# A change to a kernel

A Trainium2 kernel in raw Bass. Each change is traced through the code before it is run; then its result is given, and at the end why.

## The inputs

From the reference program:

~~~python
kernel_name = 'mk_adaln_d1_jaxref_r4_9c84b6'
~~~

The reference program's inputs, by name, type and shape:

~~~text
L0_attn_X: float32 [4, 512, 512]
L0_attn_W_in: float32 [1536, 512]
L0_attn_b_in: float32 [1536]
L0_attn_W_out: float32 [512, 512]
L0_attn_b_out: float32 [512]
L0_ffn_gate_w: float32 [64, 512]
L0_ffn_gu_w: float32 [64, 256, 512]
L0_ffn_dp_w: float32 [64, 512, 128]
L0_ffn_sh_gate_w: float32 [128, 512]
L0_ffn_sh_up_w: float32 [128, 512]
L0_ffn_sh_down_w: float32 [512, 128]
L0_ffn_sh_gate1_w: float32 [1, 512]
L0_c: float32 [4, 512]
L0_wmod: float32 [512, 3072]
~~~

## The kernel

This version passes the check below. Parts that the changes do not touch are left out, as marked.

~~~python
from contextlib import ExitStack
import numpy as np
import concourse.bass as bass
from concourse import mybir
ALU = mybir.AluOpType
ACT = mybir.ActivationFunctionType
F32 = mybir.dt.float32
BF16 = mybir.dt.bfloat16
I32 = mybir.dt.int32
U32 = mybir.dt.uint32
P = 128
BATCH = 4
SEQ = 512
D = 512
KC = D // P
TPB = SEQ // P
TOKENS = BATCH * SEQ
TILES = TOKENS // P
ROT = D // 2
HALF = ROT // 2
EXPERTS = 64
TOPK = 8
INNER = 128
EV = EXPERTS + 1
GU = 2 * INNER
WROW = KC * GU + D
WSLOTS = 4
SLOT_COLS = TOKENS // P
PAD_ID = TOKENS
ROWS = TOKENS + P
EXPERT_TILES = TOKENS * TOPK // P + EXPERTS
PLAN = EXPERT_TILES + 8
ROUND = 8
AHEAD = 5
YBUFS = 4
ROUNDS = EXPERT_TILES // ROUND
assert AHEAD <= ROUND == PLAN - EXPERT_TILES
DUMMY_COL = EV * SLOT_COLS
NMOD = 6
LN_EPS = 1e-5
NEG = -3.0e38
C_ID, C_TRI, C_TRI65, C_IOTA, C_FLAT = 0, 128, 256, 256 + EV, 256 + EV + EXPERTS
C_TOK = C_FLAT + PLAN
CONSTS = C_TOK + TILES
class Tally:
    def __init__(self, sem, start=0):
        self.sem, self.start, self.n = sem, start, 0
    def mark(self, ins):
        ins.then_inc(self.sem, 1)
        self.n += 1
        return self.start + self.n
def build(nc, x_in, w_in, b_col, b_row, w_out, b_out, gates, experts, c_t, w_mod, tables, rope_rows,
          rope_cols, out):
    slots = nc.dram_tensor("slot_table", [P * EXPERTS * SLOT_COLS, 2], I32)
    h2_rows = nc.dram_tensor("h2_rows", [ROWS, D], F32)
    acc = [nc.dram_tensor(f"ffn_sum{i}", [ROWS, D], F32) for i in range(2)]
    mod_rows = nc.dram_tensor("mod_rows", [BATCH, NMOD * D], F32)
    ctx = ExitStack()
    with ctx:
        def sb(name, shape, dt=F32):
            return ctx.enter_context(nc.sbuf_tensor(name, shape, dt))
        def sem(name):
            return ctx.enter_context(nc.semaphore(name))
# ... lines 64 to 86 left out
        xn = sb("xn", [P, TPB, D])
        h2 = sb("h2", [P, TPB, D])
        h2T = sb("h2T", [P, KC, SEQ])
        rows_a = sb("rows_a", [P, 3, D])
        rows_b = sb("rows_b", [P, 2, D])
        rows_g = sb("rows_g", [P, BATCH, D])
        gate_w = sb("gate_w", [P, KC, EV])
# ... lines 94 to 154 left out
        rounds_i = sb("rounds_i", [1, 1], I32)
        xg = [a[:, i, :] for a in (xn, h2) for i in range(TPB)]
        ids = [sb(f"ids{i}", [P, 2], I32) for i in range(ROUND)]
        xT = [h2T[:, i, :].rearrange("p (k t) -> p k t", k=KC) for i in range(4)]
# ... lines 159 to 162 left out
        sum_b = [front[:, TILES * D:].rearrange("p (g d) -> p g d", g=b_front)[:, g, :] if g < b_front else
                 wqkv[:, (g - b_front) * D:(g - b_front + 1) * D] for g in range(TILES)]
        modr = [h2[0:BATCH, 0:3, :], h2T[0:BATCH, 0:3, :]]
        bout_r = h2[0:BATCH, 3, :]
        first = [h2T[0:BATCH, 3, :], shared_inter[0:BATCH, :]]
        mod_t = [shared_w[0:BATCH, i * D:(i + 1) * D] for i in range(3)]
        bank = [ctx.enter_context(nc.psum_tensor(f"bank{i}", [P, 512], F32)) for i in range(8)]
# ... lines 170 to 180 left out
        s_rows_a = sem("s_rows_a")
        s_rows_b = sem("s_rows_b")
        s_rows_g = sem("s_rows_g")
        s_zero = sem("s_zero")
# ... lines 185 to 207 left out
        s_pres = sem("s_pres")
        s_res = sem("s_res")
        s_tpA = sem("s_tpA")
        s_hT = sem("s_hT")
# ... lines 212 to 220 left out
        s_as = sem("s_as")
        s_woa = sem("s_woa")
        s_o = sem("s_o")
        s_or = sem("s_or")
        s_mv2 = sem("s_mv2")
        s_xn2 = sem("s_xn2")
        s_h2m = sem("s_h2m")
        s_shw = sem("s_shw")
        s_shg = sem("s_shg")
# ... lines 230 to 233 left out
        s_shx = sem("s_shx")
        s_h2 = sem("s_h2")
        s_tpC = sem("s_tpC")
        s_h2T = sem("s_h2T")
        s_g = sem("s_g")
# ... lines 239 to 251 left out
        s_plan = sem("s_plan")
        s_w = sem("s_w")
        s_xg = [sem(f"s_xg{i}") for i in range(ROUND)]
        s_ids = sem("s_ids")
        s_T = sem("s_T")
        s_xT = sem("s_xT")
        s_G = sem("s_G")
        s_sl = sem("s_sl")
        s_in = sem("s_in")
        s_I = sem("s_I")
        s_iT = sem("s_iT")
        s_d = sem("s_d")
        s_y = sem("s_y")
        s_sc = [sem("s_sc0"), sem("s_sc1")]
        s_fl = [sem(f"s_fl{i}") for i in range(TILES // 2)]
        s_fs = sem("s_fs")
        s_fm = sem("s_fm")
        s_fo = sem("s_fo")
        s_out = sem("s_out")
        x_view = x_in.rearrange("(b i p) d -> b p i d", i=TPB, p=P)
        out_view = out.rearrange("(g p) d -> p g d", p=P)
        x_tiles = x[:, :].rearrange("p (g d) -> p g d", g=TILES)
        h2_view = h2_rows[0:TOKENS, :].rearrange("(b i p) d -> b p i d", i=TPB, p=P)
        acc_view = [a[0:TOKENS, :].rearrange("(g p) d -> p g d", p=P) for a in acc]
        ex_view = experts
        def x_at(g):
            return x[:, bass.ds(g * D, D)]
        def mod_row(m, b):
            return mod_rows[b, m * D:(m + 1) * D].unsqueeze(0).to_broadcast([P, D])
        def apart(eng):
            eng.nop(nofuse=True)
        def rounds_used(eng):
            return eng.value_load(rounds_i[0:1, 0:1], min_val=0, max_val=ROUNDS - 1) + 1
        block = ctx.enter_context(nc.Block())
        @block.sync
        def _(sp):
            sp.dma_start(cT[:, :], c_t).then_inc(s_small, 16)
            sp.dma_start(bqc[:, :], b_col).then_inc(s_small, 16)
            sp.dma_start(bout_r, b_out.to_broadcast([BATCH, D])).then_inc(s_small, 16)
            def load_wmod(m):
                sp.dma_start(wmod[m], w_mod[:, :, m * D:(m + 1) * D]).then_inc(s_wmod[m], 16)
            load_wmod(0)
            load_wmod(1)
            sp.dma_start(x_tiles[:, 0:TPB, :], x_view[0]).then_inc(s_x0, 16)
            sp.dma_start(const[:, :], tables).then_inc(s_const, 16)
            load_wmod(2)
            sp.dma_start(win[:, :, D:3 * D], w_in[:, :, D:3 * D]).then_inc(s_win[1], 16)
            sp.dma_start(bias_kv[:, :, :], b_row.unsqueeze(0).to_broadcast([P, 2, D])).then_inc(s_att, 16)
            sp.dma_start(kcos[:, :, :], rope_rows[0]).then_inc(s_att, 16)
            sp.dma_start(ksin[:, :, :], rope_rows[1]).then_inc(s_att, 16)
            sp.dma_start(win[:, :, 0:D], w_in[:, :, 0:D]).then_inc(s_win[0], 16)
            sp.dma_start(qcos[:, :], rope_cols[0]).then_inc(s_late, 16)
            sp.dma_start(qsin[:, :], rope_cols[1]).then_inc(s_late, 16)
            sp.dma_start(wo[:, :, :], w_out).then_inc(s_late, 16)
            sp.dma_start(gate_w[:, :, :], gates).then_inc(s_late, 16)
            def load_rows_a(b):
                for m in range(3):
                    sp.dma_start(rows_a[:, m, :], mod_row(m, b)).then_inc(s_rows_a, 16)
            def load_rows_b(b):
                for m in range(2):
                    sp.dma_start(rows_b[:, m, :], mod_row(3 + m, b)).then_inc(s_rows_b, 16)
            def store_rows(half):
                sp.wait_ge(s_modr, half + 1)
                sp.dma_start(mod_rows[:, :].rearrange("b (m d) -> b m d", m=NMOD)[:, 3 * half:3 * half + 3, :],
                             modr[half]).then_inc(s_modw, 16)
                sp.wait_ge(s_modw, 16 * (half + 1))
            store_rows(0)
            load_rows_a(0)
            sp.dma_start(x_tiles[:, TPB:2 * TPB, :], x_view[1]).then_inc(s_x1, 16)
            for m in range(3, NMOD):
                load_wmod(m)
            for b in range(2, BATCH):
                sp.dma_start(x_tiles[:, b * TPB:(b + 1) * TPB, :], x_view[b]).then_inc(s_xrest, 16)
            store_rows(1)
            load_rows_b(0)
            for b in range(BATCH):
                sp.dma_start(rows_g[:, b, :], mod_row(5, b)).then_inc(s_rows_g, 16)
            sp.dma_start(shared_w[:, :], experts[0]).then_inc(s_shw, 16)
            sp.wait_ge(s_fill, 2)
            sp.dma_start(slots[:, :].rearrange("(p c) w -> p c w", p=P), tbl[:, 0:EXPERTS * SLOT_COLS, :]).then_inc(s_prefill, 16)
            sp.dma_start(h2_rows[TOKENS:ROWS, :], zrow[:, :]).then_inc(s_zero, 16)
            for a in acc:
                sp.dma_start(a[:, :].rearrange("(g p) d -> p g d", p=P),
                             zrow[:, :].unsqueeze(1).to_broadcast([P, ROWS // P, D])).then_inc(s_zero, 16)
            for b in range(BATCH):
                if b + 1 < BATCH:
                    sp.wait_ge(s_woa, KC * (b + 1))
                    sp.wait_ge(s_res, TPB * (b + 1))
                    load_rows_a(b + 1)
                sp.wait_ge(s_h2, TPB * (b + 1))
                sp.dma_start(h2_view[b], h2[:, :, :]).then_inc(s_h2w, 16)
                if b + 1 < BATCH:
                    load_rows_b(b + 1)
            def load_w(e):
                slot = (e & (WSLOTS - 1)) * WROW
                sp.dma_start(wqkv[:, bass.ds(slot, WROW)], ex_view[bass.ds(e, 1)].rearrange("o p w -> (o p) w")).then_inc(s_w, 16)
            for e in range(1, WSLOTS + 1):
                if e > 1:
                    sp.wait_ge(s_w, 16 * (e - 1))
                load_w(e)
            for done in s_scat:
                sp.wait_ge(done, 16 * TOPK * TILES // 2)
            for i in range(4):
                n = EXPERTS * SLOT_COLS // 4
                sp.dma_start(tbl[:, SLOT_COLS + i * n:SLOT_COLS + (i + 1) * n, :],
                             slots[:, :].rearrange("(p c) w -> p c w", p=P)[:, i * n:(i + 1) * n, :]).then_inc(s_tbl[i], 16)
            sp.wait_ge(s_plan, 2)
            with sp.Fori(WSLOTS + 1, EV) as e:
                done = sp.value_load(cum_i[0:1, bass.ds(e - WSLOTS, 1)], min_val=1, max_val=EXPERT_TILES)
                sp.wait_ge(s_d, done)
                apart(sp)
                sp.wait_ge(s_w, 16 * e - 16)
                apart(sp)
                load_w(e)
            sp.wait_ge(s_w, 16 * EXPERTS)
            used = rounds_used(sp)
            for added in s_sc:
                sp.wait_ge(added, used * (16 * ROUND // 2))
            apart(sp)
            for g in range(0, TILES, 2):
# ... lines 372 to 380 left out
        def _(pool):
            pool.memset(tbl[:, :, :], 0).then_inc(s_pres, 1)
            pool.memset(zrow[:, :], 0.0).then_inc(s_fill, 1)
            pool.wait_ge(s_pres, 1)
            pool.iota(tbl[:, :, 0], pattern=[[0, DUMMY_COL + 1]], base=PAD_ID, channel_multiplier=1).then_inc(s_fill, 1)
            PRES = 2 * TPB
            def residual(b):
                t = Tally(s_pres, PRES * b + 1)
                for i in range(TPB):
                    g = x_at(b * TPB + i)
                    pool.wait_ge(s_rows_a, 48 * (b + 1))
                    pool.wait_ge(s_xn, TPB * b + i + 1)
                    if i:
                        pool.wait_ge(s_res, TPB * b + i)
                    elif not (isinstance(b, int) and b == 0):
                        pool.wait_ge(s_res, TPB * b)
                    apart(pool)
                    a = t.mark(pool.tensor_tensor(pool_t, xn[:, i, :], rows_a[:, 1, :], ALU.mult))
                    c = t.mark(pool.tensor_tensor(g, g, rows_a[:, 2, :], ALU.add))
                    pool.wait_ge(s_pres, c)
                    apart(pool)
                    pool.tensor_tensor(g, g, pool_t, ALU.add).then_inc(s_res, 1)
            def scatter(b):
                for i in range(TPB):
                    pool.wait_ge(s_place, 2 * (b + 1 + (i if b == BATCH - 1 else 0)))
                    for k in range(TOPK):
                        pool.indirect_dma_start(
                            out=slots[:, :], out_offset=bass.IndirectOffsetOnAxis(ap=place[b % 2][:, i, k:k + 1], axis=0),
                            in_=pay[b % 2][:, i, k, :], in_offset=None).then_inc(s_scat[b % 2], 16)
            residual(0)
            residual(1)
            residual(2)
            pool.wait_ge(s_prefill, 16)
            scatter(0)
            residual(3)
            for b in range(1, BATCH):
                scatter(b)
            pool.wait_ge(s_tbl[0], 16)
            pool.wait_ge(s_plan, 2)
            pool.wait_ge(s_h2w, 16 * BATCH)
            pool.wait_ge(s_tpC, KC * BATCH)
            pool.wait_ge(s_zero, 48)
            def added(r, s, back):
                return 16 * (ROUND // 2) * r + 16 * (s // 2 - back // 2 + 1)
            def gather(t, r, s):
                col = pool.value_load(plan[0:1, 0, bass.ds(t, 1)], min_val=0, max_val=DUMMY_COL)
                if not (isinstance(t, int) and t < ROUND):
                    pool.wait_ge(s_sc[s % 2], added(r, s, ROUND))
                pool.tensor_copy(ids[s][:, :], tbl[:, bass.ds(col, 1), :].rearrange("p o w -> p (o w)")).then_inc(s_ids, 1)
                pool.wait_ge(s_ids, t + 1)
                if not (isinstance(t, int) and t < ROUND):
                    pool.wait_ge(s_T, t - ROUND + 1)
                apart(pool)
                pool.indirect_dma_start(
                    out=xg[s], out_offset=None, in_=h2_rows[:, :],
                    in_offset=bass.IndirectOffsetOnAxis(ap=ids[s][:, 0:1], axis=0)).then_inc(s_xg[s], 16)
            def add_rows(t, r, s):
                pool.wait_ge(s_y, t + 1)
                if not (isinstance(t, int) and t < 2):
                    pool.wait_ge(s_sc[s % 2], added(r, s, 2))
                apart(pool)
                pool.indirect_dma_start(
                    out=acc[s % 2][:, :], out_offset=bass.IndirectOffsetOnAxis(ap=ids[s][:, 0:1], axis=0),
                    in_=yb[s % YBUFS], in_offset=None, compute_op=ALU.add).then_inc(s_sc[s % 2], 16)
            for n in range(AHEAD):
                gather(n, 0, n)
            for i in range(1, 4):
                pool.wait_ge(s_tbl[i], 16)
            def round_pool(r):
                for s in range(ROUND):
                    n = s + AHEAD
                    gather(r * ROUND + n, r + n // ROUND, n % ROUND)
                    add_rows(r * ROUND + s, r, s)
# ... lines 454 to 460 left out
            for g in range(TILES):
                pool.wait_ge(s_fl[g // 2], 32)
                pool.tensor_tensor(sum_a[:, g, :], sum_a[:, g, :], sum_b[g], ALU.add).then_inc(s_fs, 1)
        @block.scalar
        def _(sc):
            sc.wait_ge(s_small, 48)
            sc.activation(silu_c[:, :], cT[:, :], ACT.Silu).then_inc(s_silu, 1)
            def take_root(b, n):
                sc.wait_ge(s_var[n], b + 1)
                sc.activation(root[:, n, :], var[:, n, :], ACT.Sqrt).then_inc(s_root[n], 1)
            def norm1(b):
                take_root(b, 0)
                sc.wait_ge(s_mv, b + 1)
                if not (isinstance(b, int) and b == 0):
                    sc.wait_ge(s_tpA, KC * b)
                    sc.wait_ge(s_res, TPB * b)
                for i in range(TPB):
                    sc.activation(xn[:, i, :], x_at(b * TPB + i), ACT.Identity, bias=shift[:, i:i + 1],
                                  scale=rstd[:, i:i + 1]).then_inc(s_xn, 1)
            def turned_h(b):
                sc.wait_ge(s_modv, 1)
                if b:
                    sc.wait_ge(s_q, KC * b)
                for c in range(KC):
                    sc.wait_ge(s_tpA, KC * b + c + 1)
                    at = c * BATCH + b
                    sc.activation(hT[:, c, :], bank[c % 2][:, :], ACT.Identity, bias=firstc[:, at:at + 1],
                                  scale=firstc[:, KC * BATCH + at:KC * BATCH + at + 1]).then_inc(s_hT, 1)
            def key_norms(b):
                for i in range(TPB):
                    sc.wait_ge(s_kro, TPB * b + i + 1)
                    if i == 0 and b:
                        sc.wait_ge(s_rn, b)
                    if i == 0 and b >= 3:
                        sc.wait_ge(s_shi, b - 2)
                    if i or b:
                        sc.wait_ge(s_ksq, TPB * b + i)
                    sc.activation(square_junk, kb, ACT.Square, accum_out=ksq[:, i:i + 1]).then_inc(s_ksq, 1)
                take_root(b, 2)
            def take_q(b):
                if b:
                    sc.wait_ge(s_o, TPB * b)
                for c in range(KC):
                    sc.wait_ge(s_q, KC * b + c + 1)
                    sc.activation(qT[:, c, :], bank[4 + c % 2][:, :], ACT.Identity,
                                  bias=bqc[:, c:c + 1]).then_inc(s_qT, 1)
            def norm2(b):
                if b:
                    sc.wait_ge(s_h2w, 16 * b)
                take_root(b, 1)
                sc.wait_ge(s_mv2, b + 1)
                for i in range(TPB):
                    sc.activation(h2[:, i, :], x_at(b * TPB + i), ACT.Identity, bias=shift2[:, i:i + 1],
                                  scale=rstd2[:, i:i + 1]).then_inc(s_xn2, 1)
            def turned_h2(b):
                if b:
                    sc.wait_ge(s_shg, b)
                for c in range(KC):
                    sc.wait_ge(s_tpC, KC * b + c + 1)
                    at = c * BATCH + b
                    sc.activation(h2T[:, c, :], bank[c % 2][:, :], ACT.Identity, scale=secondc[:, at:at + 1],
                                  bias=secondc[:, KC * BATCH + at:KC * BATCH + at + 1]).then_inc(s_h2T, 1)
            def exponents(b):
                if b:
                    sc.wait_ge(s_place, 2 * b)
                sc.wait_ge(s_top, b + 1)
                for i in range(TPB):
                    sc.activation(etop[:, i, :], topv[:, i, :], ACT.Exp, bias=ntop[:, i:i + 1],
                                  accum_out=esum[:, i:i + 1]).then_inc(s_ex, 1)
                if b:
                    sc.wait_ge(s_gate, b)
                sc.activation(esh[:, :], logit[:, :, 0], ACT.Exp, scale=-1.0).then_inc(s_ex, 1)
            def shared_silu(b):
                sc.wait_ge(s_shg, b + 1)
                if b:
                    sc.wait_ge(s_shi, b)
                sc.wait_ge(s_ksq, TPB * min(b + 3, BATCH))
                sc.activation(shared_act[:, :], bank[2][:, :], ACT.Silu).then_inc(s_shs, 1)
            norm1(0)
            turned_h(0)
            key_norms(0)
            norm1(1)
            take_q(0)
            turned_h(1)
            key_norms(1)
            for b in range(BATCH):
                if b + 2 < BATCH:
                    norm1(b + 2)
                norm2(b)
                if b + 1 < BATCH:
                    take_q(b + 1)
                if b + 2 < BATCH:
                    turned_h(b + 2)
                    key_norms(b + 2)
                turned_h2(b)
                exponents(b)
                shared_silu(b)
            def take_x(t, s):
                sc.wait_ge(s_T, t + 1)
                if not (isinstance(t, int) and t < 4):
                    sc.wait_ge(s_G, t - 3)
                sc.activation(h2T[:, s % 4, :], bank[s % 2][:, :], ACT.Copy).then_inc(s_xT, 1)
            def silu(t, s):
                sc.wait_ge(s_G, t + 1)
                if not (isinstance(t, int) and t < 2):
                    sc.wait_ge(s_in, t - 1)
                sc.activation(act[s % 2], bank[2 + s % 2][:, 0:INNER], ACT.Silu).then_inc(s_sl, 1)
            def round_act(r):
                for s in range(ROUND):
                    take_x(r * ROUND + s + 1, s + 1)
                    silu(r * ROUND + s, s)
            take_x(0, 0)
            round_act(0)
            sc.wait_ge(s_plan, 2)
            used = rounds_used(sc)
            with sc.Fori(1, ROUNDS) as r:
                with sc.If(r < used):
                    round_act(r)
        @block.vector
        def _(ve):
            def step(t, ins):
                ve.wait_ge(t.sem, t.mark(ins))
            t0 = Tally(s_v)
            ve.memset(ones_bf[:, :], 1.0).then_inc(s_cst, 1)
            ve.memset(ones1[:, :], 1.0).then_inc(s_cst, 1)
            ve.memset(mask[:, :, 0:1], 1.0).then_inc(s_cst, 1)
            ve.memset(seen[:, TPB, :], 0.0).then_inc(s_cst, 1)
            ve.wait_ge(s_const, 16)
            ve.tensor_copy(tri_bf[:, :], const[:, C_TRI:C_TRI + P]).then_inc(s_cst, 1)
            def one_over_root(t, n, to):
                step(t, ve.reciprocal(to, root[:, n, :]))
                step(t, ve.tensor_tensor(corr[:, n, :], to, to, ALU.mult))
                step(t, ve.tensor_tensor(corr[:, n, :], corr[:, n, :], var[:, n, :], ALU.mult))
                step(t, ve.tensor_scalar(corr[:, n, :], corr[:, n, :], -0.5, 1.5, ALU.mult, ALU.add))
            def stats1(b):
                t = Tally(s_vl, (2 * TPB + 5) * b)
                if not (isinstance(b, int) and b == 0):
                    ve.wait_ge(s_xn, TPB * b)
                    ve.wait_ge(s_mv, b)
                for i in range(TPB):
                    a = t.mark(ve.bn_stats(stats[:, i, :], x_at(b * TPB + i)))
                for i in range(TPB):
                    ve.wait_ge(s_vl, a - TPB + 1 + i)
                    apart(ve)
                    c = t.mark(ve.bn_aggr(mean_var[:, i, :], stats[:, i, :]))
                ve.wait_ge(s_vl, c)
                ve.tensor_scalar(var[:, 0, :], mean_var[:, :, 1], LN_EPS, None, ALU.add).then_inc(s_var[0], 1)
                ve.wait_ge(s_root[0], b + 1)
                one_over_root(t, 0, rstd[:, :])
                step(t, ve.tensor_tensor(rstd[:, :], rstd[:, :], corr[:, 0, :], ALU.mult))
                ve.scalar_tensor_tensor(out=shift[:, :], in0=mean_var[:, :, 0], scalar=-1.0, in1=rstd[:, :],
                                        op0=ALU.mult, op1=ALU.mult).then_inc(s_mv, 1)
# ... lines 613 to 615 left out
            t0.mark(ve.tensor_copy(first[0], mod_bank[0]))
            step(t0, ve.tensor_scalar(first[1], mod_bank[1], 1.0, None, ALU.add))
            ve.nop().then_inc(s_first, 1)
            ve.wait_ge(s_modT, 1)
            ve.tensor_copy(firstc[:, :], bank[2][:, 0:2 * KC * BATCH]).then_inc(s_modv, 1)
            def away_from_zero(m, to):
                g = mod_bank[m]
                ve.wait_ge(s_mod, m + 1)
                t0.mark(ve.tensor_scalar(mod_t[0], g, 0.0, 2.0, ALU.is_ge, ALU.mult))
                step(t0, ve.tensor_scalar(mod_t[2], g, -1.0, 0.25, ALU.mult, ALU.max))
                step(t0, ve.tensor_tensor(mod_t[1], g, mod_t[2], ALU.max))
                step(t0, ve.tensor_scalar(mod_t[2], mod_t[0], -1.0, None, ALU.add))
                step(t0, ve.tensor_tensor(to, mod_t[2], mod_t[1], ALU.mult))
            away_from_zero(2, modr[0][:, 0, :])
            step(t0, ve.tensor_tensor(mod_t[0], bout_r, first[0], ALU.add))
            t0.mark(ve.tensor_tensor(modr[0][:, 1, :], modr[0][:, 0, :], first[1], ALU.mult))
            step(t0, ve.tensor_tensor(modr[0][:, 2, :], modr[0][:, 0, :], mod_t[0], ALU.mult))
            ve.nop().then_inc(s_modr, 1)
            VA = TPB * 6 + 4
            VQ = 4 + 1
            def keys_values(b):
                t = Tally(s_va, VA * b)
                for i in range(TPB):
                    ve.wait_ge(s_kv, 2 * TPB * b + 2 * i + 1)
                    if i or not (isinstance(b, int) and b == 0):
                        ve.wait_ge(s_ksq, TPB * b + i)
                        ve.wait_ge(s_kvp, TPB * b + i)
                    t.mark(ve.tensor_tensor(kb, bank[2][:, :], bias_kv[:, 0, :], ALU.add))
                    ve.wait_ge(s_va, t.start + t.n)
                    ve.nop().then_inc(s_kvr, 1)
# ... lines 646 to 648 left out
                    step(t, ve.tensor_tensor(kb[:, 0:ROT], kb[:, 0:ROT], kcos[:, i, :], ALU.mult))
                    step(t, ve.tensor_tensor(kb[:, 0:ROT], kb[:, 0:ROT], rope_t[:, 0:ROT], ALU.add))
                    ve.nop().then_inc(s_kro, 1)
                    ve.wait_ge(s_kv, 2 * TPB * b + 2 * i + 2)
                    step(t, ve.tensor_tensor(vb, bank[3][:, :], bias_kv[:, 1, :], ALU.add))
                    ve.nop().then_inc(s_kvr, 1)
                    if i == 0 and not (isinstance(b, int) and b == 0):
# ... lines 656 to 666 left out
            def rope_queries(b):
                t = Tally(s_vq, VQ * b)
                ve.wait_ge(s_qT, KC * b + 2)
                if not (isinstance(b, int) and b == 0):
                    ve.wait_ge(s_qro, 2 * b)
                t.mark(ve.tensor_tensor(rope_q[0], qT[:, 1, :], qsin[:, :], ALU.mult))
                c = t.mark(ve.tensor_tensor(rope_q[1], qT[:, 0, :], qsin[:, :], ALU.mult))
                ve.wait_ge(s_vq, c)
                t.mark(ve.tensor_tensor(qT[:, 0, :], qT[:, 0, :], qcos[:, :], ALU.mult))
                c = t.mark(ve.tensor_tensor(qT[:, 1, :], qT[:, 1, :], qcos[:, :], ALU.mult))
                ve.wait_ge(s_vq, c)
                ve.tensor_tensor(qT[:, 0, :], qT[:, 0, :], rope_q[0], ALU.subtract).then_inc(s_qro, 1)
                ve.tensor_tensor(qT[:, 1, :], qT[:, 1, :], rope_q[1], ALU.add).then_inc(s_qro, 1)
                assert t.n == VQ - 1, t.n
            def weigh_w_out(b):
                t = Tally(s_vq, VQ * b + VQ - 1)
                ve.wait_ge(s_as, b + 1)
                ve.wait_ge(s_rows_a, 48 * (b + 1))
                if not (isinstance(b, int) and b == 0):
                    ve.wait_ge(s_woa, KC * b)
                step(t, ve.tensor_copy(asum[:, :], bank[6][:, 0:KC]))
                if not (isinstance(b, int) and b == 0):
                    ve.wait_ge(s_o, TPB * b)
                for k in range(KC):
                    ve.scalar_tensor_tensor(out=woa[:, k, :], in0=wo[:, k, :], scalar=asum[:, k:k + 1],
                                            in1=rows_a[:, 0, :], op0=ALU.mult, op1=ALU.mult).then_inc(s_woa, 1)
            VD = 1 + TPB * TOPK + 6
            def read_ranks(b):
                t = Tally(s_vd, VD * b)
                if b >= 2:
                    ve.wait_ge(s_scat[b % 2], 16 * TOPK * TPB * (b // 2))
                ve.wait_ge(s_rk, TPB * (b + 1))
                step(t, ve.tensor_copy(rank_all[:, :, :].rearrange("p i e -> p (i e)"), bank[6][:, 8:8 + TPB * EV]))
                ve.nop().then_inc(s_rd, 1)
                return t
            def pick_ranks(t, i):
                for k in range(TOPK):
                    c = t.mark(ve.scalar_tensor_tensor(
                        out=pick[:, k, :], in0=const[:, C_IOTA:C_IOTA + EXPERTS], scalar=topif[:, i, k:k + 1],
                        in1=rank_all[:, i, 1:EV], op0=ALU.is_equal, op1=ALU.mult,
                        accum_out=rank_f[:, i, k:k + 1]))
                ve.wait_ge(s_vd, c)
            def make_pairs(t, b, i=None):
                at, n = (slice(None), TPB) if i is None else (slice(i, i + 1), 1)
                if i is None or i == 0:
                    t.mark(ve.reciprocal(rsum[:, :], esum[:, :]))
                step(t, ve.tensor_copy(rank_i[:, at, :], rank_f[:, at, :]))
                t.mark(ve.tensor_scalar(place_r[:, at, :], rank_i[:, at, :], P - 1, 10, ALU.bitwise_and, ALU.logical_shift_left))
                t.mark(ve.tensor_scalar(place_q[:, at, :], rank_i[:, at, :], 7, None, ALU.logical_shift_right))
                step(t, ve.tensor_scalar(place_e[:, at, :], idx_i[:, at, :], 4, None, ALU.logical_shift_left))
                step(t, ve.tensor_tensor(place_q[:, at, :], place_q[:, at, :], place_e[:, at, :], ALU.bitwise_or))
                ve.tensor_tensor(place[b % 2][:, at, :], place_q[:, at, :], place_r[:, at, :], ALU.bitwise_or).then_inc(s_place, 1)
                ids_at = C_TOK + b * TPB + (i or 0)
                t_ids = const[:, ids_at:ids_at + n].unsqueeze(2).to_broadcast([P, n, TOPK])
                ve.tensor_copy(pay[b % 2][:, at, :, 0], t_ids).then_inc(s_pay, 1)
                ve.wait_ge(s_pay, b + 1 + (i or 0))
                ve.tensor_tensor(pay[b % 2][:, at, :, 1].bitcast(F32), etop[:, at, :],
                                 rsum[:, at].unsqueeze(2).to_broadcast([P, n, TOPK]), ALU.mult).then_inc(s_place, 1)
                assert t.n == VD or i is not None, t.n
            VB = 3 * TPB + 5
            def add_x(b):
                t = Tally(s_vb, VB * b)
                early = b and b < BATCH - 1
                if early:
                    find = read_ranks(b - 1)
                    pick_ranks(find, 0)
                if b:
                    ve.wait_ge(s_mv2, b)
                    ve.wait_ge(s_xn2, TPB * b)
                for i in range(TPB):
                    g = x_at(b * TPB + i)
                    if early and i + 1 < TPB:
                        pick_ranks(find, i + 1)
                    elif early:
                        make_pairs(find, b - 1)
                    ve.wait_ge(s_o, TPB * b + i + 1)
                    ve.wait_ge(s_res, TPB * b + i + 1)
                    step(t, ve.tensor_tensor(g, bank[4 + i % 2][:, :], g, ALU.add))
                    ve.nop().then_inc(s_or, 1)
                    step(t, ve.bn_stats(stats2[:, i, :], g))
                    apart(ve)
                    step(t, ve.bn_aggr(mean_var2[:, i, :], stats2[:, i, :]))
                ve.tensor_scalar(var[:, 1, :], mean_var2[:, :, 1], LN_EPS, None, ALU.add).then_inc(s_var[1], 1)
                ve.wait_ge(s_root[1], b + 1)
                one_over_root(t, 1, rstd2[:, :])
                step(t, ve.tensor_tensor(rstd2[:, :], rstd2[:, :], corr[:, 1, :], ALU.mult))
                ve.scalar_tensor_tensor(out=shift2[:, :], in0=mean_var2[:, :, 0], scalar=-1.0,
                                        in1=rstd2[:, :], op0=ALU.mult, op1=ALU.mult).then_inc(s_mv2, 1)
                assert t.n == VB
            def finish_h2(b):
                ve.wait_ge(s_rows_b, 32 * (b + 1))
                ve.wait_ge(s_tpC, KC * (b + 1))
                for i in range(TPB):
                    ve.wait_ge(s_xn2, TPB * b + i + 1)
                    ve.tensor_tensor(h2[:, i, :], h2[:, i, :], rows_b[:, 0, :], ALU.mult).then_inc(s_h2m, 1)
                    ve.wait_ge(s_h2m, TPB * b + i + 1)
                    ve.tensor_tensor(h2[:, i, :], h2[:, i, :], rows_b[:, 1, :], ALU.add).then_inc(s_h2, 1)
            VC = 2 + 4 * TPB + 4
            def choose(b):
                t = Tally(s_vc, VC * b)
                if b:
                    ve.wait_ge(s_rk, TPB * b)
                    ve.wait_ge(s_ex, (TPB + 1) * b)
                step(t, ve.tensor_copy(seen[:, 0, :], seen[:, TPB, :]))
                ve.wait_ge(s_g, TPB * (b + 1))
                step(t, ve.tensor_copy(logit[:, :, :].rearrange("p i e -> p (i e)"), bank[7][:, 0:TPB * EV]))
                apart(ve)
                for i in range(TPB):
                    c = t.mark(ve.max(topv[:, i, :], logit[:, i, 1:EV]))
                ve.wait_ge(s_vc, c)
                ve.tensor_scalar(ntop[:, :], topv[:, :, 0], -1.0, None, ALU.mult).then_inc(s_top, 1)
                for i in range(TPB):
                    t.mark(ve.match_replace(replaced[:, i, :], topv[:, i, :], logit[:, i, 1:EV], NEG))
                ve.wait_ge(s_vc, t.start + t.n)
                step(t, ve.tensor_tensor(mask[:, :, 1:EV], replaced[:, :, :], logit[:, :, 1:EV], ALU.not_equal))
                for i in range(TPB):
                    step(t, ve.tensor_tensor(seen[:, i + 1, :], seen[:, i, :], mask[:, i, :], ALU.add))
                    ve.nop().then_inc(s_mask, 1)
                for i in range(TPB):
                    c = t.mark(ve.max_index(topi[:, i, :], topv[:, i, :], logit[:, i, 1:EV]))
                ve.wait_ge(s_vc, c)
                t.mark(ve.tensor_copy(topif[:, :, :], topi[:, :, :]))
                t.mark(ve.tensor_copy(idx_i[:, :, :], topi[:, :, :]))
                ve.wait_ge(s_ex, (TPB + 1) * (b + 1))
                step(t, ve.tensor_scalar(sh1[:, :], esh[:, :], 1.0, None, ALU.add))
                ve.reciprocal(gate_sh[:, b * TPB:(b + 1) * TPB], sh1[:, :]).then_inc(s_gate, 1)
                assert t.n == VC, t.n
            def shared_inner(b):
                ve.wait_ge(s_shs, b + 1)
                if b:
                    ve.wait_ge(s_shd, TPB * b)
                ve.tensor_tensor(shared_inter[:, :], bank[3][:, :], shared_act[:, :], ALU.mult).then_inc(s_shi, 1)
            def shared_sum(b):
                ve.wait_ge(s_rows_g, 16 * BATCH)
                for i in range(TPB):
                    g = b * TPB + i
                    ve.wait_ge(s_shd, g + 1)
                    if g:
                        ve.wait_ge(s_shx, g)
                    ve.scalar_tensor_tensor(out=shared_out, in0=bank[2 + i % 2][:, :], scalar=gate_sh[:, g:g + 1],
                                            in1=rows_g[:, b, :], op0=ALU.mult, op1=ALU.mult).then_inc(s_sht, 1)
                    ve.wait_ge(s_sht, g + 1)
                    ve.tensor_tensor(x_at(g), x_at(g), shared_out, ALU.add).then_inc(s_shx, 1)
            ve.wait_ge(s_att, 16 * 3)
            keys_values(0)
            ve.wait_ge(s_x1, 16)
            stats1(1)
            away_from_zero(5, modr[1][:, 2, :])
            t0.mark(ve.tensor_scalar(modr[1][:, 0, :], mod_bank[4], 1.0, None, ALU.add))
            step(t0, ve.tensor_copy(modr[1][:, 1, :], mod_bank[3]))
            ve.nop().then_inc(s_modr, 1)
            ve.wait_ge(s_late, 16 * 4)
            rope_queries(0)
            ve.wait_ge(s_modT, 2)
            ve.tensor_copy(secondc[:, :], bank[0][:, 0:2 * KC * BATCH]).then_inc(s_modv, 1)
            weigh_w_out(0)
            keys_values(1)
            ve.wait_ge(s_xrest, 16 * (BATCH - 2))
            for b in range(BATCH):
                if b + 2 < BATCH:
                    stats1(b + 2)
                add_x(b)
                if b + 1 < BATCH:
                    rope_queries(b + 1)
                if b == BATCH - 2:
                    choose(b)
                if b and b < BATCH - 1:
                    shared_sum(b - 1)
                if b + 1 < BATCH:
                    weigh_w_out(b + 1)
                if b + 2 < BATCH:
                    keys_values(b + 2)
                if b != BATCH - 2:
                    choose(b)
                if b >= BATCH - 2:
                    find = read_ranks(b)
                    for i in range(TPB):
                        pick_ranks(find, i)
                        if b == BATCH - 1:
                            make_pairs(find, b, i)
                    if b < BATCH - 1:
                        make_pairs(find, b)
                finish_h2(b)
                if b == BATCH - 1:
                    shared_sum(b - 1)
                shared_inner(b)
            ve.wait_ge(s_cnt, 1)
            step(t0, ve.tensor_copy(count_i[:, :], bank[6][0:EV, 0:1]))
            step(t0, ve.tensor_scalar(count_f[:, :], count_i[:, :], float(P - 1), None, ALU.add))
            step(t0, ve.tensor_copy(count_i[:, :], count_f[:, :]))
            step(t0, ve.tensor_scalar(tiles_i[:, :], count_i[:, :], 7, None, ALU.logical_shift_right))
            step(t0, ve.tensor_copy(tiles_f[:, :], tiles_i[:, :]))
            step(t0, ve.tensor_scalar(tiles_f[:, :], tiles_f[:, :], 1.0, None, ALU.max))
            step(t0, ve.memset(tiles_f[0:1, :], 0.0))
            step(t0, ve.tensor_scalar(col_step[:, :], tiles_f[:, :], -1.0, float(SLOT_COLS), ALU.mult, ALU.add))
            ve.tensor_copy(tiles_f[:, :], tiles_f[:, :]).then_inc(s_ntile, 1)
            ve.wait_ge(s_cum, 1)
            step(t0, ve.tensor_copy(cum[:, :], bank[6][0:EV, 1:2]))
            t0.mark(ve.tensor_copy(cum_i[:, :], bank[6][0:1, 8:8 + EV]))
            step(t0, ve.tensor_scalar(rounds_f[:, :], bank[6][0:1, 8 + EV - 1:8 + EV], -1.0, None, ALU.add))
            step(t0, ve.tensor_copy(rounds_i[:, :], rounds_f[:, :]))
            step(t0, ve.tensor_scalar(rounds_i[:, :], rounds_i[:, :], ROUND.bit_length() - 1, None, ALU.logical_shift_right))
            ve.tensor_scalar(past[:, :], const[0:EV, C_FLAT:C_FLAT + PLAN], cum[:, 0:1], None, ALU.is_ge).then_inc(s_past, 1)
            ve.wait_ge(s_flat, 1)
            t0.mark(ve.tensor_tensor(plan_f[:, 0, :], bank[7][0:1, 0:PLAN], const[0:1, C_FLAT:C_FLAT + PLAN], ALU.add))
            step(t0, ve.tensor_scalar(plan_f[:, 1, :], bank[7][0:1, 256:256 + PLAN], float(EV - 1), None, ALU.min))
            step(t0, ve.tensor_scalar(plan_f[:, 0, :], plan_f[:, 0, :], float(DUMMY_COL), None, ALU.min))
            ve.tensor_copy(plan[:, 0, :], plan_f[:, 0, :]).then_inc(s_plan, 1)
            ve.tensor_copy(plan[:, 1, :], plan_f[:, 1, :]).then_inc(s_plan, 1)
            shared_sum(BATCH - 1)
            def gated(t, s):
                ve.wait_ge(s_sl, t + 1)
                if not (isinstance(t, int) and t < 2):
                    ve.wait_ge(s_I, t - 1)
                ve.scalar_tensor_tensor(out=inter[s % 2], in0=bank[2 + s % 2][:, INNER:GU],
                                        scalar=ids[s][:, 1:2].bitcast(F32), in1=act[s % 2],
                                        op0=ALU.mult, op1=ALU.mult).then_inc(s_in, 1)
            def take_y(t, r, s):
                ve.wait_ge(s_d, t + 1)
                if not (isinstance(t, int) and t < YBUFS):
                    ve.wait_ge(s_sc[s % 2], 16 * (ROUND // 2) * r + 16 * (s // 2 - YBUFS // 2 + 1))
                ve.tensor_copy(yb[s % YBUFS], bank[4 + s % 2][:, :]).then_inc(s_y, 1)
            def take_inter(t, s):
                ve.wait_ge(s_I, t + 1)
                if not (isinstance(t, int) and t < 2):
                    ve.wait_ge(s_d, t - 1)
                ve.tensor_copy(iT[s % 2], bank[6 + s % 2][:, 0:P]).then_inc(s_iT, 1)
            def round_ve(r):
                for s in range(ROUND):
                    t = r * ROUND + s
                    if not (isinstance(t, int) and t < 2):
                        take_y(t - 2, r if s >= 2 else r - 1, (s - 2) % ROUND)
                    if not (isinstance(t, int) and t < 1):
                        take_inter(t - 1, (s - 1) % 2)
                    gated(t, s)
# ... lines 902 to 910 left out
            for g in range(TILES):
                ve.wait_ge(s_fs, g + 1)
                ve.tensor_tensor(sum_a[:, g, :], sum_a[:, g, :], rows_g[:, g // TPB, :], ALU.mult).then_inc(s_fm, 1)
                ve.wait_ge(s_fm, g + 1)
                ve.tensor_tensor(x_at(g), x_at(g), sum_a[:, g, :], ALU.add).then_inc(s_fo, 1)
        @block.tensor
        def _(pe):
            pe.wait_ge(s_silu, 1)
            def modulate(m):
                pe.wait_ge(s_wmod[m], 16)
                for k in range(KC):
                    mm = pe.matmul(mod_bank[m], silu_c[:, k * BATCH:(k + 1) * BATCH], wmod[m][:, k, :],
                                   start=(k == 0), stop=(k == KC - 1))
                mm.then_inc(s_mod, 1)
# ... lines 925 to 959 left out
            def queries(b):
                for c in range(KC):
                    if c < 2 and b:
                        pe.wait_ge(s_or, TPB * b)
                    if c >= 2:
                        pe.wait_ge(s_qT, KC * b + c - 1)
                    for k in range(KC):
                        mm = pe.matmul(bank[4 + c % 2][:, :], win[:, k, c * P:(c + 1) * P], hT[:, k, :],
                                       start=(k == 0), stop=(k == KC - 1))
                    mm.then_inc(s_q, 1)
            def sum_keys(b):
                pe.wait_ge(s_rn, b + 1)
                pe.wait_ge(s_kvp, TPB * (b + 1))
                if b:
                    pe.wait_ge(s_woa, KC * b)
                if b >= 2:
                    pe.wait_ge(s_rd, b - 1)
                for c in range(KC):
                    for i in range(TPB):
                        mm = pe.matmul(bank[6][:, c:c + 1], kv[:, i, c * P:(c + 1) * P], krn[:, i:i + 1],
                                       start=(i == 0), stop=(i == TPB - 1))
                mm.then_inc(s_as, 1)
            def project(b):
                pe.wait_ge(s_qT, KC * (b + 1))
                pe.wait_ge(s_qro, 2 * (b + 1))
                pe.wait_ge(s_woa, KC * (b + 1))
                for i in range(TPB):
                    if i >= 2:
                        pe.wait_ge(s_or, TPB * b + i - 1)
                    for k in range(KC):
                        mm = pe.matmul(bank[4 + i % 2][:, :], qT[:, k, i * P:(i + 1) * P], woa[:, k, :],
                                       start=(k == 0), stop=(k == KC - 1))
                    mm.then_inc(s_o, 1)
            def turn_h2(b):
                pe.wait_ge(s_xn2, TPB * (b + 1))
                pe.wait_ge(s_hT, KC * min(b + 3, BATCH))
                if b:
                    pe.wait_ge(s_h2T, KC * b)
                for c in range(KC):
                    if c >= 2:
                        pe.wait_ge(s_h2T, KC * b + c - 1)
                    for i in range(TPB):
                        mm = pe.transpose(bank[c % 2][:, i * P:(i + 1) * P], h2[:, i, c * P:(c + 1) * P], ident)
                    mm.then_inc(s_tpC, 1)
            def score(b):
                pe.wait_ge(s_h2T, KC * (b + 1))
                if b:
                    pe.wait_ge(s_top, b)
                for i in range(TPB):
                    for k in range(KC):
                        mm = pe.matmul(bank[7][:, i * EV:(i + 1) * EV], h2T[:, k, i * P:(i + 1) * P], gate_w[:, k, :],
                                       start=(k == 0), stop=(k == KC - 1))
                    mm.then_inc(s_g, 1)
            def shared_gate_up(b):
                pe.wait_ge(s_shw, 16)
                pe.wait_ge(s_kvr, 2 * TPB * min(b + 3, BATCH))
                if b:
                    pe.wait_ge(s_sht, TPB * b)
                for j in range(2):
                    for k in range(KC):
                        at = k * GU + j * INNER
                        mm = pe.matmul(bank[2 + j][:, :], shared_w[:, at:at + INNER], h2T[:, k, :],
                                       start=(k == 0), stop=(k == KC - 1))
                mm.then_inc(s_shg, 1)
            def shared_down(b):
                pe.wait_ge(s_shi, b + 1)
                for i in range(TPB):
                    if i >= 2:
                        pe.wait_ge(s_sht, TPB * b + i - 1)
                    pe.matmul(bank[2 + i % 2][:, :], shared_inter[:, i * P:(i + 1) * P], shared_w[:, KC * GU:WROW],
                              start=True, stop=True).then_inc(s_shd, 1)
            def rank(b):
                pe.wait_ge(s_woa, KC * min(b + 2, BATCH))
                if b:
                    pe.wait_ge(s_rd, b)
                for i in range(TPB):
                    pe.wait_ge(s_mask, TPB * b + i + 1)
                    o = bank[6][:, 8 + i * EV:8 + (i + 1) * EV]
                    pe.matmul(o, tri_bf[:, :], mask[:, i, :], start=True, stop=False)
                    pe.matmul(o, ones_bf[:, :], seen[:, i, :], start=False, stop=True).then_inc(s_rk, 1)
            turn_h(0)
            pe.wait_ge(s_win[1], 16)
            keys_values(0)
            for m in range(3, NMOD):
                modulate(m)
            pe.wait_ge(s_modr, 1)
            pe.wait_ge(s_win[0], 16)
            queries(0)
            pe.wait_ge(s_modr, 2)
            for m in range(2):
                for c in range(KC):
                    at = (m * KC + c) * BATCH
                    mm = pe.transpose(bank[0][:, at:at + BATCH], modr[1][:, m, c * P:(c + 1) * P], ident[0:BATCH, 0:BATCH])
            mm.then_inc(s_modT, 1)
            sum_keys(0)
            pe.wait_ge(s_modv, 2)
            turn_h(1)
            keys_values(1)
            pe.wait_ge(s_late, 16 * 4)
            pe.wait_ge(s_cst, 5)
            for b in range(BATCH):
                project(b)
                if b + 1 < BATCH:
                    queries(b + 1)
                if b == BATCH - 2:
                    turn_h2(b)
                    score(b)
                if b and b < BATCH - 1:
                    shared_down(b - 1)
                if b + 1 < BATCH:
                    sum_keys(b + 1)
                if b + 2 < BATCH:
                    turn_h(b + 2)
                    keys_values(b + 2)
                if b != BATCH - 2:
                    turn_h2(b)
                    score(b)
                if b >= BATCH - 2:
                    rank(b)
                if b == BATCH - 1:
                    shared_down(b - 1)
                shared_gate_up(b)
                if b < BATCH - 2:
                    rank(b)
            pe.wait_ge(s_rd, BATCH)
            pe.matmul(bank[6][0:EV, 0:1], seen[:, TPB, :], ones_bf[:, 0:1], start=True, stop=True).then_inc(s_cnt, 1)
            pe.wait_ge(s_ntile, 1)
            pe.matmul(bank[6][0:EV, 1:2], const[0:EV, C_TRI65:C_TRI65 + EV], tiles_f[:, :], start=True, stop=True)
            pe.matmul(bank[6][0:1, 8:8 + EV], tiles_f[:, :], const[0:EV, C_TRI65:C_TRI65 + EV],
                      start=True, stop=True).then_inc(s_cum, 1)
            pe.wait_ge(s_past, 1)
            pe.matmul(bank[7][0:1, 0:PLAN], col_step[:, :], past[:, :], start=True, stop=True)
            pe.matmul(bank[7][0:1, 256:256 + PLAN], ones1[0:EV, :], past[:, :], start=True, stop=True).then_inc(s_flat, 1)
            shared_down(BATCH - 1)
            def turn(t, r, s):
                pe.wait_ge(s_xg[s], 16 * (r + 1))
                if not (isinstance(t, int) and t < 2):
                    pe.wait_ge(s_xT, t - 1)
                for k in range(KC):
                    mm = pe.transpose(bank[s % 2][:, k * P:(k + 1) * P], xg[s][:, k * P:(k + 1) * P], ident)
                mm.then_inc(s_T, 1)
            def gate_up(t, s, w):
                for k in range(KC):
                    mm = pe.matmul(bank[2 + s % 2][:, 0:GU], xT[s % 4][:, k, :], wqkv[:, bass.ds(w + k * GU, GU)],
                                   start=(k == 0), stop=(k == KC - 1))
                mm.then_inc(s_G, 1)
            def down(t, s, w):
                pe.wait_ge(s_iT, t + 1)
                if not (isinstance(t, int) and t < 2):
                    pe.wait_ge(s_y, t - 1)
                pe.matmul(bank[4 + s % 2][:, :], iT[s % 2], wqkv[:, bass.ds(w + KC * GU, D)],
                          start=True, stop=True).then_inc(s_d, 1)
            def turn_inter(t, s):
                pe.wait_ge(s_in, t + 1)
                if not (isinstance(t, int) and t < 2):
                    pe.wait_ge(s_iT, t - 1)
                pe.transpose(bank[6 + s % 2][:, 0:P], inter[s % 2], ident).then_inc(s_I, 1)
            def expert_of(t):
                e = pe.value_load(plan[0:1, 1, bass.ds(t, 1)], min_val=1, max_val=EXPERTS)
                return (e & (WSLOTS - 1)) * WROW, e * 16
# ... lines 1120 to 1188 left out
def kernel(**inputs):
    import concourse.bacc as _bacc
    from concourse.bass_utils import run_bass_kernel_spmd as _run
    nc = _bacc.Bacc("TRN2", target_bir_lowering=False, num_devices=1)
    arrays, args = {}, []
    for name, a in _layout(inputs).items():
        arrays[f"in_{name}"] = a
        args.append(nc.dram_tensor(f"in_{name}", a.shape, mybir.dt.from_np(a.dtype), kind="ExternalInput").ap())
    out = nc.dram_tensor("out_dram", (TOKENS, D), F32, kind="ExternalOutput").ap()
    build(nc, *args, out)
    r = _run(nc, [arrays], core_ids=[0])
    return r.results[0]["out_dram"].reshape(BATCH, SEQ, D)
~~~

## The check

Each version is built for the chip and then run in the instruction-level simulator with its race detector on. The run must end, and the outputs must be finite and agree with the reference within bounds. A version can fail by a data race, a semaphore race, a deadlock, NaN or inf, wrong values, a read of memory that it has not written, or a refusal by the build. The simulator fills memory that was never written with NaN and refuses most reads of bytes that still belong to an earlier tile.

## Change 1, to the kernel above

~~~diff
--- before.py
+++ after.py
@@ -280,6 +280,13 @@
             return mod_rows[b, m * D:(m + 1) * D].unsqueeze(0).to_broadcast([P, D])
         def apart(eng):
             eng.nop(nofuse=True)
+        def finish_h2(eng, b):
+            eng.wait_ge(s_rows_b, 32 * (b + 1))
+            eng.wait_ge(s_tpC, KC * (b + 1))
+            for i in range(TPB):
+                eng.tensor_tensor(h2[:, i, :], h2[:, i, :], rows_b[:, 0, :], ALU.mult).then_inc(s_h2m, 1)
+                eng.wait_ge(s_h2m, TPB * b + i + 1)
+                eng.tensor_tensor(h2[:, i, :], h2[:, i, :], rows_b[:, 1, :], ALU.add).then_inc(s_h2, 1)
         def rounds_used(eng):
             return eng.value_load(rounds_i[0:1, 0:1], min_val=0, max_val=ROUNDS - 1) + 1
         block = ctx.enter_context(nc.Block())
@@ -333,11 +340,14 @@
             for a in acc:
                 sp.dma_start(a[:, :].rearrange("(g p) d -> p g d", p=P),
                              zrow[:, :].unsqueeze(1).to_broadcast([P, ROWS // P, D])).then_inc(s_zero, 16)
+            def next_rows_a(b):
+                sp.wait_ge(s_woa, KC * b)
+                sp.wait_ge(s_res, TPB * b)
+                load_rows_a(b)
+            next_rows_a(1)
             for b in range(BATCH):
-                if b + 1 < BATCH:
-                    sp.wait_ge(s_woa, KC * (b + 1))
-                    sp.wait_ge(s_res, TPB * (b + 1))
-                    load_rows_a(b + 1)
+                if b + 2 < BATCH:
+                    next_rows_a(b + 2)
                 sp.wait_ge(s_h2, TPB * (b + 1))
                 sp.dma_start(h2_view[b], h2[:, :, :]).then_inc(s_h2w, 16)
                 if b + 1 < BATCH:
@@ -410,11 +420,15 @@
             residual(0)
             residual(1)
             residual(2)
+            finish_h2(pool, 0)
             pool.wait_ge(s_prefill, 16)
             scatter(0)
+            finish_h2(pool, 1)
             residual(3)
-            for b in range(1, BATCH):
-                scatter(b)
+            scatter(1)
+            finish_h2(pool, 2)
+            scatter(2)
+            scatter(3)
             pool.wait_ge(s_tbl[0], 16)
             pool.wait_ge(s_plan, 2)
             pool.wait_ge(s_h2w, 16 * BATCH)
@@ -552,9 +566,12 @@
                 if b + 2 < BATCH:
                     turned_h(b + 2)
                     key_norms(b + 2)
+                if b == BATCH - 1:
+                    shared_silu(b - 1)
                 turned_h2(b)
                 exponents(b)
-                shared_silu(b)
+                if b != BATCH - 2:
+                    shared_silu(b)
             def take_x(t, s):
                 sc.wait_ge(s_T, t + 1)
                 if not (isinstance(t, int) and t < 4):
@@ -753,14 +770,6 @@
                 ve.scalar_tensor_tensor(out=shift2[:, :], in0=mean_var2[:, :, 0], scalar=-1.0,
                                         in1=rstd2[:, :], op0=ALU.mult, op1=ALU.mult).then_inc(s_mv2, 1)
                 assert t.n == VB
-            def finish_h2(b):
-                ve.wait_ge(s_rows_b, 32 * (b + 1))
-                ve.wait_ge(s_tpC, KC * (b + 1))
-                for i in range(TPB):
-                    ve.wait_ge(s_xn2, TPB * b + i + 1)
-                    ve.tensor_tensor(h2[:, i, :], h2[:, i, :], rows_b[:, 0, :], ALU.mult).then_inc(s_h2m, 1)
-                    ve.wait_ge(s_h2m, TPB * b + i + 1)
-                    ve.tensor_tensor(h2[:, i, :], h2[:, i, :], rows_b[:, 1, :], ALU.add).then_inc(s_h2, 1)
             VC = 2 + 4 * TPB + 4
             def choose(b):
                 t = Tally(s_vc, VC * b)
@@ -826,6 +835,8 @@
                 if b + 2 < BATCH:
                     stats1(b + 2)
                 add_x(b)
+                if b == BATCH - 1:
+                    shared_inner(b - 1)
                 if b + 1 < BATCH:
                     rope_queries(b + 1)
                 if b == BATCH - 2:
@@ -846,10 +857,11 @@
                             make_pairs(find, b, i)
                     if b < BATCH - 1:
                         make_pairs(find, b)
-                finish_h2(b)
                 if b == BATCH - 1:
+                    finish_h2(ve, b)
                     shared_sum(b - 1)
-                shared_inner(b)
+                if b != BATCH - 2:
+                    shared_inner(b)
             ve.wait_ge(s_cnt, 1)
             step(t0, ve.tensor_copy(count_i[:, :], bank[6][0:EV, 0:1]))
             step(t0, ve.tensor_scalar(count_f[:, :], count_i[:, :], float(P - 1), None, ALU.add))
@@ -1059,6 +1071,8 @@
             pe.wait_ge(s_cst, 5)
             for b in range(BATCH):
                 project(b)
+                if b == BATCH - 1:
+                    shared_gate_up(b - 1)
                 if b + 1 < BATCH:
                     queries(b + 1)
                 if b == BATCH - 2:
@@ -1078,7 +1092,8 @@
                     rank(b)
                 if b == BATCH - 1:
                     shared_down(b - 1)
-                shared_gate_up(b)
+                if b != BATCH - 2:
+                    shared_gate_up(b)
                 if b < BATCH - 2:
                     rank(b)
             pe.wait_ge(s_rd, BATCH)
~~~

### Trace

1. The hunks in order.
 - `finish_h2(eng, b)` moves to build scope; it touches h2, rows_b, s_h2m and s_h2, and loses `wait_ge(s_xn2, ...)`.
 - SP: `next_rows_a(1)` before the loop, then `next_rows_a(b + 2)` before the h2 store while `b + 2 < BATCH`; rows_a, s_rows_a, s_woa, s_res.
 - Pool: finish_h2(0), (1), (2) placed among residual and scatter; residual(3) comes after finish_h2(1).
 - ACT: shared_silu(2) moves into trip 3, before turned_h2(3); bank 2, shared_act, s_shs.
 - VE: its own finish_h2 is removed; only finish_h2(ve, 3) stays. shared_inner(2) moves after add_x(3); bank 3, shared_inter, s_shi.
 - PE: shared_gate_up(2) moves after project(3); banks 2 and 3, h2T, s_shg.

2. Dropped s_xn2 wait: can a multiply read h2 before norm2 wrote it? finish_h2 waits `s_tpC, KC * (b + 1)`. turn_h2(b) begins with `pe.wait_ge(s_xn2, TPB * (b + 1))`, and the fourth s_tpC increment of the batch sits on its last transpose. For b=0, s_tpC=4 implies s_xn2=4; for b=3, 16 implies 16. The same wait covers PE's reads of h2 before the in-place write. Each add waits s_h2m at 4b+i+1, so Pool's cores do not run ahead either. Closed by turn_h2's first line.

3. Operand legality: Pool gets tensor_tensor mult and add on F32 h2 and rows_b, both SBUF from `sb(...)`, the same form as residual's operations. No PSUM operand is involved. The waits sit directly before tensor_tensor with no `apart`; the tail of Pool has the same shape with `s_fl`, and the preceding VE form stacked more waits. finish_h2 is defined before the engine blocks and closes over names already allocated.

4. s_h2m and s_h2 now have two incrementing engines. Can VE's increments for b=3 mix with Pool's for b=2? VE first waits s_rows_b 128. load_rows_b(3) is issued by SP in trip b=2 after `wait_ge(s_h2, 12)`, so all 12 of Pool's s_h2 increments have happened. Each of them follows its s_h2m increment. VE therefore starts at 12 and waits 13..16, which only its own increments reach. SP's wait for 16 is likewise fed by VE's four. Ordered.

5. rows_a reuse. load_rows_a(2) now precedes the wait on s_h2 4. It waits s_woa 8 (weigh_w_out(1) done, the reader of row 0) and s_res 8 (residual(1) done, the reader of rows 1 and 2). load_rows_a(3) waits 12 and 12. Could a later load satisfy a wait of an earlier batch? Waits for 96 belong to residual(1) and weigh_w_out(1), both finished before load 2. Closed by next_rows_a's two waits.

6. rows_b and h2 store. load_rows_b(b+1) still follows s_h2 4(b+1), after both reads of rows_b. norm2(b) waits s_h2w 16b before overwriting h2, and that store waited s_h2. Pool's writes are therefore ordered before the next batch.

7. Deadlock, trip 0. residual(2) stands before finish_h2(0), so h2 batch 0 is not stored until residual(2) finishes. It needs s_rows_a 144 and s_xn 12. load_rows_a(2) needs s_woa 8, from weigh_w_out(1) in VE trip 0, which needs s_rows_a 96, sum_keys(1) and rope_queries(1). take_q(1) follows norm2(0), which needs no s_h2w. norm1(2) is first in ACT trip 0 and needs s_res 8. None of these wait for s_h2. With the old SP order load_rows_a(2) would have come after s_h2 4, which needs residual(2): the reordering removes that cycle.

8. Deadlock, trip 1. Pool: scatter(0) needs s_place 2 from make_pairs(0) inside add_x(1), which needs rank(0) (PE trip 0), project(1) and s_res 8. Nothing there needs finish_h2(1). finish_h2(1) needs s_rows_b 64 (issued in SP trip 0) and s_tpC 8. turn_h2(1) stands behind turn_h(3) and keys_values(3) on PE (bodies not printed); their ACT part starts with norm1(3), needing s_res 12 from residual(2), already done. norm2(1) needs s_h2w 16, fed by finish_h2(0). sum_keys(2) needs s_rd 1, from read_ranks(0) in add_x(1). SP's next_rows_a(3) needs s_woa 12, from weigh_w_out(2), in VE trip 1 and before any need of s_h2 8. key_norms(3) needs s_shi 1, and shared_inner(0) is still in VE trip 0.

9. Deadlock, trip 2. residual(3) needs s_rows_a 192 and s_xn 16, both met by step 8. scatter(1) needs s_place 4, from make_pairs(1) in add_x(2), which needs s_rk 8, s_o up to 11 and s_res up to 11. norm2(2) needs s_h2w 32, fed by finish_h2(1), which Pool reaches before scatter(1). Then finish_h2(2): s_rows_b 96 issued after s_h2 8, and s_tpC 12 from turn_h2(2). turned_h2(2) needs s_shg 2, from shared_gate_up(1), still in PE trip 1. read_ranks(2) needs s_scat[0] at 512, from scatter(0). It closes.

10. Deadlock, trip 3. norm2(3) needs s_h2w 48, fed by finish_h2(2), and s_mv2 4 from add_x(3), which needs s_o 16 and s_res 16. PE runs project(3), whose s_or waits are fed by add_x(3), then shared_gate_up(2): s_sht 8 comes from shared_sum(1) in VE trip 2. shared_silu(2) needs s_shg 3, s_shi 2 and s_ksq 16. shared_inner(2) needs s_shs 3 and s_shd 8 from shared_down(1). turned_h2(3) needs s_shg 3 and s_tpC 13 up. choose(3), read_ranks(3) (s_scat[1] at 512 from scatter(1)) and make_pairs(3, i) follow. finish_h2(ve, 3) gets s_rows_b 128. PE then runs shared_down(2) with s_shi 3, and shared_sum(2) feeds s_sht 12 for shared_gate_up(3). No circle.

11. Banks 2 and 3 and h2T under the delay. shared_gate_up(2) writes banks 2 and 3 after s_sht 8, the last read of shared_down(1). It reads h2T of batch 2; the overwriting turned_h2(3) waits s_shg 3. shared_silu(2) reads bank 2 and shared_inner(2) bank 3; shared_down(2) writes both only after s_shi 3, which is behind both reads (shared_inner waited s_shs 3). shared_act is rewritten by shared_silu(3) after s_shi 3; shared_inter is rewritten at b=2 after s_shd 8. The order of s_shg, s_shs, s_shi and s_shd per batch stays 0,1,2,3.

12. Waits lost with VE's removed finish_h2(0..2): s_rows_b, s_tpC, s_xn2, s_h2m. Does later VE code lean on them? add_x(b) waits s_mv2 b and s_xn2 4b itself before rewriting shift2 and rstd2. choose waits s_rk and s_ex itself. read_ranks and shared_sum carry their own waits. Closed.

13. Late reuse. Gathers write xn and h2 after Pool waits s_h2w 64, s_tpC 16 and the scatters' s_place, which come after add_x(3) and hence s_res 16. pool_t and shared_out are allocated in omitted lines; residual(3) may now run later, and whether pool_t shares bytes with anything cannot be read here. In the earlier order residual(3) could already overlap VE's trip 2.

14. Nothing found fails. The riskiest new access is Pool's in-place h2 multiply without an s_xn2 wait, closed by `pe.wait_ge(s_xn2, TPB * (b + 1))` ahead of s_tpC; next is the shared s_h2m, ordered through load_rows_b(3). The residue is the unseen aliasing of pool_t. The forecast is a pass.

Verdict before the run: it passes the check (chance of passing: 85 in 100).

### Result

The version passed the check.

## Why change 1 passed

A near version deadlocked:

~~~text
DeadlockException: Deadlock detected!
simulate(): machine quiescent with 50 timeline(s) still parked — deadlock:
  core 0 I-102: parked on SemWait { wait: SyncWait { sync_type: semaphore, id: 178, ant_name: Some("s_h2"), wait_mode: sem_ge_imm, wait_value: Some(4), wait_reg: None }, receive_overhead_ns: 0 }
  core 0 I-1689: parked on SemWait { wait: SyncWait { sync_type: semaphore, id: 152, ant_name: Some("s_res"), wait_mode: sem_ge_imm, wait_value: Some(12), wait_reg: None }, receive_overhead_ns: 8 }
[cut]
~~~

From that version to this one:

~~~diff
--- before.py
+++ after.py
@@ -341,9 +341,12 @@
                 sp.dma_start(a[:, :].rearrange("(g p) d -> p g d", p=P),
                              zrow[:, :].unsqueeze(1).to_broadcast([P, ROWS // P, D])).then_inc(s_zero, 16)
+            def next_rows_a(b):
+                sp.wait_ge(s_woa, KC * b)
+                sp.wait_ge(s_res, TPB * b)
+                load_rows_a(b)
+            next_rows_a(1)
             for b in range(BATCH):
-                if b + 1 < BATCH:
-                    sp.wait_ge(s_woa, KC * (b + 1))
-                    sp.wait_ge(s_res, TPB * (b + 1))
-                    load_rows_a(b + 1)
+                if b + 2 < BATCH:
+                    next_rows_a(b + 2)
                 sp.wait_ge(s_h2, TPB * (b + 1))
                 sp.dma_start(h2_view[b], h2[:, :, :]).then_inc(s_h2w, 16)
~~~

The code decides this. Pool issues `residual(2)` before `finish_h2(pool, 0)`, so the first four increments of s_h2 come only after `residual(2)`, whose wait is `pool.wait_ge(s_rows_a, 48 * (b + 1))`, that is 144.

Here SP calls `next_rows_a(b + 2)` in trip 0 ahead of `sp.wait_ge(s_h2, TPB * (b + 1))`. It needs s_woa 8 and s_res 8, from `weigh_w_out(1)` and `residual(1)`, and neither needs s_h2. Those two waits also protect rows_a: all readers of batch 1 have finished before it is overwritten.

The near version kept `load_rows_a(b + 1)` in the loop, so batch 2's rows came in trip 1, after the wait for s_h2 4. SP waits for Pool's `finish_h2(pool, 0)`, Pool waits in `residual(2)` for SP's load. The message shows the first edge: I-102 on s_h2 with value 4. I-1689, on s_res 12, waits for `residual(2)` to end; likely it is ACT's `norm1(3)`, which waits `s_res, TPB * b`; VE's `add_x(2)` would park on s_res 9 first.

In the kernel before the change the same SP order was safe because VE ran `finish_h2(0)`, with no dependence on `residual(2)`.

On a chip. No chip run of this version is shown, and a pass in the simulator leaves that open.

The trace in hindsight. The forecast was right. Step 7 decided it: it found that `load_rows_a(2)` in the old order would stand behind s_h2 4, and the near version's message shows that wait. Recounted: s_rows_a 144, s_woa 8, s_res 8 in step 7; s_woa 12 in step 8; 512 in steps 9 and 10; 13 to 16 in step 4. Step 8 leans on the unprinted bodies of `turn_h` and `keys_values`, and step 13 leaves open what pool_t shares; the pass settles both for the simulator only. Step 3 argued partly from similar lines in the passing code, and the build's acceptance settles it.

To carry over. When work that feeds a semaphore moves to another engine's queue, check what stands ahead of it there, and whether the engine that waits on that semaphore issues a load the earlier work needs only after that wait.
